# Opening LayerNorm transposes: regrouping them on the tensor engine and sharing their PSUM evacuation between the scalar and vector engines

A Trainium2 kernel in raw Bass for eight cores, reviewed for correctness before it was run.

## The reference

~~~python
import numpy as np
import jax
import jax.numpy as jnp
def _softmax(x, axis=-1):
    return jax.nn.softmax(x, axis=axis)
def _gelu(x):
    return jax.nn.gelu(x, approximate=True)
def _silu(x):
    return jax.nn.silu(x)
def _sigmoid(x):
    return jax.nn.sigmoid(x)
def _layernorm(x, axis=-1, eps=1e-5):
    m = jnp.mean(x, axis=axis, keepdims=True)
    v = jnp.var(x, axis=axis, keepdims=True)
    return (x - m) / jnp.sqrt(v + eps)
def _scatter_add(tgt, idx, src, axis=0):
    return tgt.at[idx].add(src)
def _segment_sum(src, seg, n):
    return jax.ops.segment_sum(src, seg, n)
kernel_name = 'mk_seq_preln_d1_jaxref_1024_c8040d'
def setup_inputs(seed: int = 0):
    np.random.seed(seed)
    _w = jnp.asarray
    def _L0_attn_setup():
        import jax, jax.numpy as jnp
        import numpy as np
        HEAD = 8
        BLOCK = 64
        D_MODEL = 1024
        key = jax.random.key(seed)
        ks = jax.random.split(key, 9)
        d = D_MODEL
        s = 0.02
        return {'src': jax.random.normal(ks[0], (4, 4096, d), dtype=jnp.float32), 'Wq': jax.random.normal(ks[1], (d, d), dtype=jnp.float32) * s, 'bq': jax.random.normal(ks[2], (d,), dtype=jnp.float32) * s, 'Wk': jax.random.normal(ks[3], (d, d), dtype=jnp.float32) * s, 'bk': jax.random.normal(ks[4], (d,), dtype=jnp.float32) * s, 'Wv': jax.random.normal(ks[5], (d, d), dtype=jnp.float32) * s, 'bv': jax.random.normal(ks[6], (d,), dtype=jnp.float32) * s, 'Wo': jax.random.normal(ks[7], (d, d), dtype=jnp.float32) * s, 'bo': jax.random.normal(ks[8], (d,), dtype=jnp.float32) * s}
    _L0_attn_in = _L0_attn_setup()
    def _L0_ffn_setup():
        import jax, jax.numpy as jnp
        import numpy as np
        import math
        BETA = 0.9
        THRESHOLD = 1.0
        NUM_STEPS = 5
        ALPHA = 2.0
        @jax.custom_vjp
        def spike_fn(u):
            return (u > 0).astype(u.dtype)
        def _spike_fwd(u):
            return (spike_fn(u), u)
        def _spike_bwd(u, g):
            s = jnp.pi / 2.0 * ALPHA * u
            return (g * (ALPHA / 2.0) / (1.0 + s * s),)
        spike_fn.defvjp(_spike_fwd, _spike_bwd)
        key = jax.random.key(seed)
        k1, k2, k3 = jax.random.split(key, 3)
        n_embd = 1024
        x = jax.random.normal(k1, (4, 2048, n_embd), dtype=jnp.float32)
        W_fc = jax.random.normal(k2, (4 * n_embd, n_embd), dtype=jnp.float32) / math.sqrt(n_embd)
        W_proj = jax.random.normal(k3, (n_embd, 4 * n_embd), dtype=jnp.float32) / math.sqrt(4 * n_embd)
        return {'x': x, 'W_fc': W_fc, 'W_proj': W_proj}
    _L0_ffn_in = _L0_ffn_setup()
    _d = {
        "L0_attn_src": _L0_attn_in["src"],
        "L0_attn_Wq": _L0_attn_in["Wq"],
        "L0_attn_bq": _L0_attn_in["bq"],
        "L0_attn_Wk": _L0_attn_in["Wk"],
        "L0_attn_bk": _L0_attn_in["bk"],
        "L0_attn_Wv": _L0_attn_in["Wv"],
        "L0_attn_bv": _L0_attn_in["bv"],
        "L0_attn_Wo": _L0_attn_in["Wo"],
        "L0_attn_bo": _L0_attn_in["bo"],
        "L0_ffn_W_fc": _L0_ffn_in["W_fc"],
        "L0_ffn_W_proj": _L0_ffn_in["W_proj"],
    }
    _x0 = _d["L0_attn_src"]
    _d["L0_attn_src"] = jax.random.normal(jax.random.fold_in(jax.random.key(seed), 1), (8, 2048, 1024), dtype=_x0.dtype)
    del _x0
    return _d
def reference(L0_attn_src, L0_attn_Wq, L0_attn_bq, L0_attn_Wk, L0_attn_bk, L0_attn_Wv, L0_attn_bv, L0_attn_Wo, L0_attn_bo, L0_ffn_W_fc, L0_ffn_W_proj):
    def _L0_attn_ref(src, Wq, bq, Wk, bk, Wv, bv, Wo, bo):
        import jax, jax.numpy as jnp
        import numpy as np
        HEAD = 8
        BLOCK = 64
        D_MODEL = 1024
        B, S, D = src.shape
        H, bs = (HEAD, BLOCK)
        dk = D // H
        nb = S // bs
        q = (src @ Wq + bq).reshape(B, nb, bs, H, dk)
        k = (src @ Wk + bk).reshape(B, nb, bs, H, dk)
        v = (src @ Wv + bv).reshape(B, nb, bs, H, dk)
        scores = jnp.einsum('bnqhd,bnkhd->bhnqk', q, k) * dk ** (-0.5)
        probs = jax.nn.softmax(scores, axis=-1)
        out = jnp.einsum('bhnqk,bnkhd->bnqhd', probs, v).reshape(B, S, D)
        return out @ Wo + bo
    def _L0_ffn_ref(x, W_fc, W_proj):
        import jax, jax.numpy as jnp
        import numpy as np
        import math
        BETA = 0.9
        THRESHOLD = 1.0
        NUM_STEPS = 5
        ALPHA = 2.0
        @jax.custom_vjp
        def spike_fn(u):
            return (u > 0).astype(u.dtype)
        def _spike_fwd(u):
            return (spike_fn(u), u)
        def _spike_bwd(u, g):
            s = jnp.pi / 2.0 * ALPHA * u
            return (g * (ALPHA / 2.0) / (1.0 + s * s),)
        spike_fn.defvjp(_spike_fwd, _spike_bwd)
        h = jnp.square(jax.nn.relu(jnp.einsum('bsd,fd->bsf', x, W_fc)))
        y = jnp.einsum('bsf,df->bsd', h, W_proj)
        def step(mem, _):
            reset = jax.lax.stop_gradient(spike_fn(mem - THRESHOLD))
            mem_new = BETA * mem + y - reset * THRESHOLD
            spk = spike_fn(mem_new - THRESHOLD)
            return (mem_new, spk)
        mem0 = jnp.zeros_like(y)
        _, spks = jax.lax.scan(step, mem0, None, length=NUM_STEPS)
        return jnp.sum(spks, axis=0) / NUM_STEPS
    x = L0_attn_src
    x = x + _L0_attn_ref(_layernorm(x, axis=-1), L0_attn_Wq, L0_attn_bq, L0_attn_Wk, L0_attn_bk, L0_attn_Wv, L0_attn_bv, L0_attn_Wo, L0_attn_bo)
    x = x + _L0_ffn_ref(_layernorm(x, axis=-1), L0_ffn_W_fc, L0_ffn_W_proj)
    return x
~~~

## The kernel before

This version passed the check below.

~~~python
from contextlib import ExitStack
import numpy as np
import concourse.bass as bass
import concourse.mybir as mybir
from concourse.bass_utils import run_bass_kernel_spmd
F32 = mybir.dt.float32
BF16 = mybir.dt.bfloat16
ALU = mybir.AluOpType
AX = mybir.AxisListType
ACT = mybir.ActivationFunctionType
T = 2048
D = 1024
F = 4096
DKS = float(128 ** (-0.5))
EPS = 1e-5
BETA = 0.9
THRESHOLD = 1.0
NUM_STEPS = 5
def spikes(y):
    f = np.float32
    mem, total = f(0.0), 0
    for _ in range(NUM_STEPS):
        reset = f(THRESHOLD) if mem - f(THRESHOLD) > 0 else f(0.0)
        mem = f(f(f(BETA) * mem) + y) - reset
        total += bool(mem - f(THRESHOLD) > 0)
    return total
def spike_levels():
    levels = []
    for k in range(1, NUM_STEPS + 1):
        lo, hi = np.float32(0.0), np.float32(4.0)
        while np.nextafter(lo, hi) < hi:
            mid = np.float32((np.float64(lo) + np.float64(hi)) / 2)
            if spikes(mid) >= k:
                hi = mid
            else:
                lo = mid
        levels.append(float(lo))
    return levels
def qk_keys(p, heads=range(8)):
    return [(kind, p, h) for h in heads for kind in "qk"]
def v_keys(p):
    return [("v", p, tt, half) for half in range(2) for tt in range(4)]
EARLY_UP = 21
def block_keys(b):
    if b == -1:
        return qk_keys(0)
    if b == 0:
        return qk_keys(1, range(4)) + v_keys(0) + qk_keys(1, range(4, 8)) + v_keys(1)
    if b < 3:
        return qk_keys(b + 1) + v_keys(b + 1)
    return [("up", 0, fc) for fc in range(EARLY_UP)]
BY_BLOCKS = (0, 3)
FIRST_SCORES = (-1, 10)
def scores_four(b, s):
    if (b, s) == FIRST_SCORES:
        return 0, 0
    return (b, s // 8) if b >= 0 and s in (0, 8) and (b, s) != (0, 0) else None
def softmax_pair(b, s):
    slots = [0, 4, 8, 12 if b == 0 else 11]
    return slots.index(s) if b >= 0 and s in slots else None
def turn_p_pair(b, s):
    slots = [2, 6, 10, 14 if b == 0 else 13] if b in BY_BLOCKS else [5, 9, 14, 17]
    return slots.index(s) if b >= 0 and s in slots else None
def values_four(b, s):
    slots = [16, 24] if b == 0 else [14 if b in BY_BLOCKS else 13, 18]
    return slots.index(s) if b >= 0 and s in slots else None
HALVED = 3
WARM, WARM_ASK, WARM_AGAIN = 30, 7, 6
def main_order():
    keys = []
    for b in range(-1, 4):
        keys += block_keys(b)
        if b >= 0:
            keys += [("o", b, tt, half) for tt in range(4) for half in range(2)]
    keys += [("up", 0, fc) for fc in range(EARLY_UP, 32)]
    for t in range(1, 4):
        keys += [("up", t, fc) for fc in range(32)]
    return {k: n for n, k in enumerate(keys)}
LN_STATS, LN_RSTD, LN_SCALE, LN_BLOCKS = 0, 1, 2, 3
EARLY_TURNS = (8, 11, 13, 15)
def ln_unit(b, s, step):
    if b == -1:
        return 4 + EARLY_TURNS.index(s - step + 3) if s - step + 3 in EARLY_TURNS else None
    first, apart = (13, 4) if b == 0 else (3, 4)
    n, rest = divmod(s - first - step, apart)
    return 4 * (b + 2) + n if b <= 2 and rest == 0 and 0 <= n < 4 else None
def ln_turn(b, s):
    return ln_unit(b, s, 3) if b == -1 else None
BY_DMA = 8
LAST = [(2, 0, 512), (2, 512, 512), (3, 0, 512), (3, 512, 256), (3, 768, 256)]
def turn_order():
    keys = [("x", 0)]
    for b in range(-1, 4):
        for s in range(len(block_keys(b))):
            if (i := ln_turn(b, s)) is not None:
                keys.append(("x", i))
            if b not in BY_BLOCKS and (j := turn_p_pair(b, s)) is not None:
                keys.append(("pt", b, j))
    return {k: n for n, k in enumerate(keys)}
def build_nc():
    nc = bass.Bass("TRN2", target_bir_lowering=False)
    x_h = nc.dram_tensor("x", [T, D], F32, kind="ExternalInput").ap()
    wq_h = nc.dram_tensor("Wq", [8, 128, 1024], F32, kind="ExternalInput").ap()
    wk_h = nc.dram_tensor("Wk", [8, 128, 1024], F32, kind="ExternalInput").ap()
    wv_h = nc.dram_tensor("Wv", [2, 128, 4096], F32, kind="ExternalInput").ap()
    wo_h = nc.dram_tensor("Wo", [128, 8192], F32, kind="ExternalInput").ap()
    bias_h = nc.dram_tensor("bqkv", [128, 24], F32, kind="ExternalInput").ap()
    bo_h = nc.dram_tensor("bo", [D], F32, kind="ExternalInput").ap()
    w1_h = nc.dram_tensor("Wfc", [8, 128, 4096], F32, kind="ExternalInput").ap()
    w2_h = nc.dram_tensor("Wpr", [8, 128, 4096], F32, kind="ExternalInput").ap()
    out_h = nc.dram_tensor("out", [T, D], F32, kind="ExternalOutput").ap()
    x2_h = nc.dram_tensor("x2", [T, D], F32, kind="Internal").ap()
    ctx = ExitStack()
    e = ctx.enter_context
    base = (nc.sbuf_base + 63) // 64 * 64
    def at(name, offset, cols, dtype):
        return nc.alloc_sbuf_tensor_at(name, [128, cols], dtype, offset=base + offset)
    W1A, WQ, WK, WV, WO = 0, 49152, 65536, 81920, 98304
    WORK = 114688
    wq_sb = at("wq_sb", WQ, 8192, BF16)
    wk_sb = at("wk_sb", WK, 8192, BF16)
    wv_sb = at("wv_sb", WV, 8192, BF16)
    wo_sb = at("wo_sb", WO, 8192, BF16)
    xnt = [at(f"xnt_{i}", WORK + 8192 * i, 4096, BF16) for i in range(2)]
    q_sb = at("q_sb", WORK + 16384, 4096, BF16)
    k_sb = at("k_sb", WORK + 24576, 4096, BF16)
    V_AT, ATTN_AT = WORK + 32768, WORK + 40960
    v_sb = at("v_sb", V_AT, 4096, BF16)
    attn_sb = at("attn_sb", ATTN_AT, 4096, BF16)
    p_sb = [at(f"p_sb_{i}", WORK + 57344 + 1024 * i, 512, BF16) for i in range(2)]
    pt_sb = [at(f"pt_sb_{i}", WORK + a, 512, BF16) for i, a in enumerate([59392, 60416, 58368, 96256])]
    bo_sb = at("bo_sb", WORK + 61440, 1024, F32)
    h_sb = [at(f"h_sb_{i}", WORK + 1024 * i, 512, BF16) for i in range(32)]
    xn2t = at("xn2t", WORK + 49152, 4096, BF16)
    blk = [at("blk_0", W1A + 32768, 4096, BF16), at("blk_1", WORK, 4096, BF16),
           at("blk_2", WORK + 57344, 4096, BF16)]
    w1_at = [W1A + 8192 * i for i in range(6)] + [WQ, WQ + 8192]
    w2_at = [WK, WK + 8192, WV, WV + 8192, V_AT, ATTN_AT, WO, WO + 8192]
    w1_sb = [at(f"w1_sb_{i}", a, 4096, BF16) for i, a in enumerate(w1_at)]
    w2_sb = [at(f"w2_sb_{i}", a, 4096, BF16) for i, a in enumerate(w2_at)]
    xs = [at(f"xs_{i}", W1A + 32768 + 4096 * i, 1024, F32) for i in range(4)]
    xl = [at(f"xl_{i}", WORK + 65536 + 4096 * i, 1024, F32) for i in range(2)]
    xr = [at(f"xr_{i}", WORK + 73728 + 4096 * i, 1024, F32) for i in range(4)]
    xn = [at(f"xn_{i}", WORK + 90112 + 2048 * i, 1024, BF16) for i in range(2)]
    e_sb = at("e_sb", WORK + 94208, 512, F32)
    acc_sb = at("acc_sb", WORK + 94208, 1024, BF16)
    SMALL = WORK + 97280
    ident = at("ident", SMALL, 128, BF16)
    bias_sb = at("bias_sb", SMALL + 256, 24, F32)
    bqs_sb = at("bqs_sb", SMALL + 352, 8, F32)
    eps_sb = at("eps_sb", SMALL + 384, 1, F32)
    stat = [at(f"stat_{i}", SMALL + 416 + 64 * i, 12, F32) for i in range(2)]
    mv = [at(f"mv_{i}", SMALL + 544 + 32 * i, 2, F32) for i in range(2)]
    lnv = [at(f"lnv_{i}", SMALL + 608 + 32 * i, 1, F32) for i in range(2)]
    rstd = [at(f"rstd_{i}", SMALL + 672 + 32 * i, 1, F32) for i in range(2)]
    nmax = at("nmax", SMALL + 736, 8, F32)
    ssum = at("ssum", SMALL + 768, 8, F32)
    rsum = at("rsum", SMALL + 800, 8, F32)
    table_sb = at("table_sb", SMALL + 832, 1, F32)
    ps_m = [e(nc.psum_tensor(f"ps_m{i}", [128, 512], F32)) for i in range(3)]
    ps_t = e(nc.psum_tensor("ps_t", [128, 1024], BF16))
    ps_y = [e(nc.psum_tensor(f"ps_y{i}", [128, 1024], F32)) for i in range(2)]
    ps_s = ps_y[0]
    ps_v = ps_y[1]
    ps_x = [None] + [y.bitcast(BF16) for y in (ps_y[0][:, 512:1024], ps_v[:, 0:512], ps_v[:, 512:1024])]
    def sem(name):
        return e(nc.semaphore(name))
    ld_xr = [sem(f"ld_xr{i}") for i in range(4)]
    ld_xs = [sem(f"ld_xs{i}") for i in range(4)]
    ld_xl = [sem(f"ld_xl{i}") for i in range(2)]
    ld_bias, ld_bo, ld_wo = sem("ld_bias"), sem("ld_bo"), sem("ld_wo")
    ld_wq = [sem(f"ld_wq{i}") for i in range(8)]
    ld_wk = [sem(f"ld_wk{i}") for i in range(8)]
    ld_wv = [sem(f"ld_wv{i}") for i in range(2)]
    ld_w1 = [sem(f"ld_w1{i}") for i in range(8)]
    ld_w2 = [sem(f"ld_w2{i}") for i in range(8)]
    st_x2 = [sem(f"st_x2{i}") for i in range(4)]
    st_out = [sem(f"st_out{i}") for i in range(4)]
    st_last = sem("st_last")
    full_m = [sem(f"full_m{i}") for i in range(3)]
    free_m = [sem(f"free_m{i}") for i in range(3)]
    full_t, free_t = sem("full_t"), sem("free_t")
    full_x, free_x = sem("full_x"), sem("free_x")
    ve_blk = sem("ve_blk")
    ld_turn = [sem(f"ld_turn{i}") for i in range(2)]
    full_s, free_s = sem("full_s"), sem("free_s")
    full_v, free_v = sem("full_v"), sem("free_v")
    full_y, free_y = sem("full_y"), sem("free_y")
    ac_ln, ac_rstd, ac_exp = sem("ac_ln"), sem("ac_rstd"), sem("ac_exp")
    ve_var, ve_xn, ve_p, ve_sq = sem("ve_var"), sem("ve_xn"), sem("ve_p"), sem("ve_sq")
    ve_pt = sem("ve_pt")
    ve_bqs, ve_eps, ve_out = sem("ve_bqs"), sem("ve_eps"), sem("ve_out")
    ve_c = sem("ve_c")
    gp_id, ve_zero, pe_warm = sem("gp_id"), sem("ve_zero"), sem("pe_warm")
    main_no = main_order()
    turn_no = turn_order()
    levels = spike_levels()
    def bank(key):
        return ps_m[main_no[key] % 3]
    def filled(key):
        return full_m[main_no[key] % 3], main_no[key] // 3 + 1
    def emptied(key):
        return free_m[main_no[key] % 3], main_no[key] // 3 + 1
    def p_buffer(p, j):
        return p_sb[0 if p in BY_BLOCKS else j % 2]
    def pt_buffer(p, j):
        return pt_sb[j if p in BY_BLOCKS else j % 2]
    def p_turned(p, j):
        if p in BY_BLOCKS:
            return ve_pt, 4 * BY_BLOCKS.index(p) + j + 1
        return free_t, turn_no[("pt", p, j)] + 1
    def scores_at(p, bl):
        return (bl % 2, bl // 2) if p in BY_BLOCKS else (bl // 4, bl % 4)
    def values_bank(h):
        return ps_v if h % 4 < 2 else ps_s
    def last_bank(piece):
        tt, first, n = piece
        return ps_m[0][:, 0:n] if piece == LAST[-1] else ps_y[tt % 2][:, first:first + n]
    def ln_source(i):
        if i < 4:
            return xr[i], (ld_xr[i], 16)
        if i < 8:
            return xs[i - 4], (ld_xs[i - 4], 16)
        return xl[i % 2], (ld_xl[i % 2], 64 * ((i - 8) // 2 + 1))
    def turned(i):
        return (full_x, i) if 1 <= i <= 3 else (full_t, turn_no[("x", i)] + 1)
    def turned_copied(i):
        return (free_x, i) if 1 <= i <= 3 else (free_t, turn_no[("x", i)] + 1)
    def turn_bank(i):
        return ps_x[i] if 1 <= i <= 3 else ps_t[:]
    def ln_tile(n):
        return xnt[n % 2] if n < 4 else xn2t
    def tokens(turned_tile, c, first, n):
        return turned_tile[:].rearrange("p (i c t) -> p i c t", i=4, c=8)[:, first:first + n, c, :]
    def tile_turned(n):
        if n < 2:
            return turned_copied(4 * n + 3)
        return ld_turn[n % 2], 256 * (n // 2)
    def blocks_of(n):
        return blk[0 if n < 4 else 1 if n == 4 else 2]
    def tensor_program(E):
        def turn_free(key):
            if turn_no[key] > 0:
                E.wait_ge(free_t, turn_no[key])
        def turn_x(i):
            E.wait_ge(ve_xn, i + 1)
            if i == 0:
                E.wait_ge(gp_id, 2)
            if i == 0 or i > 3:
                turn_free(("x", i))
            for c in range(8):
                m = E.transpose(turn_bank(i)[:, c * 128:(c + 1) * 128],
                                xn[i % 2][:, c * 128:(c + 1) * 128], ident[:])
            m.then_inc(turned(i)[0], 1)
        def main_free(key):
            if main_no[key] >= 3:
                E.wait_ge(free_m[main_no[key] % 3], main_no[key] // 3)
        def q_or_k(key):
            kind, p, h = key
            w_sb, loaded = (wq_sb, ld_wq) if kind == "q" else (wk_sb, ld_wk)
            if h == 0 and kind == "q":
                E.wait_ge(*tile_turned(p))
            if p == 0:
                E.wait_ge(loaded[h], 16)
            main_free(key)
            for c in range(8):
                k0 = h * 1024 + c * 128
                m = E.matmul(bank(key)[:], w_sb[:, k0:k0 + 128], tokens(xnt[p % 2], c, 0, 4),
                             start=(c == 0), stop=(c == 7))
            m.then_inc(filled(key)[0], 1)
        def q_or_k_half(key, half):
            kind, _, h = key
            w_sb, loaded = (wq_sb, ld_wq) if kind == "q" else (wk_sb, ld_wk)
            if half == 0:
                E.wait_ge(loaded[h], 16)
            if key == ("q", 0, 0):
                E.wait_ge(*turned_copied(2 * half))
                E.wait_ge(*turned_copied(2 * half + 1))
            for c in range(8):
                k0 = h * 1024 + c * 128
                m = E.matmul(bank(key)[:, half * 256:(half + 1) * 256], w_sb[:, k0:k0 + 128],
                             tokens(xnt[0], c, 2 * half, 2), start=(c == 0), stop=(c == 7))
            return m
        def v_group(key):
            _, p, tt, half = key
            if p == 0:
                E.wait_ge(ld_wv[half], 16)
            main_free(key)
            for c in range(8):
                k0 = half * 4096 + c * 512
                m = E.matmul(bank(key)[:],
                             xnt[p % 2][:, tt * 1024 + c * 128:tt * 1024 + (c + 1) * 128],
                             wv_sb[:, k0:k0 + 512], start=(c == 0), stop=(c == 7))
            m.then_inc(filled(key)[0], 1)
        def o_group(key):
            _, p, tt, half = key
            if tt == 0 and half == 0:
                E.wait_ge(free_v, 8 * p + 8)
                if p == 0:
                    E.wait_ge(ld_wo, 16 * 8)
            main_free(key)
            for h in range(8):
                k0 = h * 1024 + half * 512
                m = E.matmul(bank(key)[:], attn_sb[:, h * 512 + tt * 128:h * 512 + (tt + 1) * 128],
                             wo_sb[:, k0:k0 + 512], start=(h == 0), stop=(h == 7))
            m.then_inc(filled(key)[0], 1)
        def up_group(key):
            _, t, fc = key
            if fc == 0:
                E.wait_ge(*tile_turned(4 + t))
            if t == 0 and fc % 4 == 0:
                E.wait_ge(ld_w1[fc // 4], 16 * 4)
            main_free(key)
            for c in range(8):
                k0 = (fc % 4) * 1024 + c * 128
                m = E.matmul(bank(key)[:], w1_sb[fc // 4][:, k0:k0 + 128],
                             tokens(xn2t, c, 0, 4),
                             start=(c == 0), stop=(c == 7))
            m.then_inc(filled(key)[0], 1)
        def main(key):
            if key[0] in "qk":
                q_or_k(key)
            elif key[0] == "v":
                v_group(key)
            elif key[0] == "o":
                o_group(key)
            else:
                up_group(key)
        def scores(p, f):
            if f == 0 and p > 0:
                E.wait_ge(free_v, 8 * p)
            if p + f > 0:
                E.wait_ge(free_s, 4 * p + 2 * f)
            for h in range(4 * f, 4 * f + 4):
                E.wait_ge(*emptied(("q", p, h)))
                E.wait_ge(*emptied(("k", p, h)))
                for bl in sorted(range(8), key=lambda bl: scores_at(p, bl)):
                    half, col = scores_at(p, bl)
                    s0 = (h % 4) * 256 + col * 64
                    m = E.matmul(
                        ps_s[half * 64:half * 64 + 64, s0:s0 + 64],
                        q_sb[:, h * 512 + bl * 64:h * 512 + (bl + 1) * 64],
                        k_sb[:, h * 512 + bl * 64:h * 512 + (bl + 1) * 64],
                        start=True, stop=True)
                if h % 2 == 1:
                    m.then_inc(full_s, 1)
        def turn_p(p, j):
            E.wait_ge(ve_p, 4 * p + j + 1)
            turn_free(("pt", p, j))
            for i in range(4):
                m = E.transpose(ps_t[:, i * 128:(i + 1) * 128],
                                p_buffer(p, j)[:, i * 128:(i + 1) * 128], ident[:])
            m.then_inc(full_t, 1)
        def values(p, f):
            E.wait_ge(*p_turned(p, 2 * f + 1))
            E.wait_ge(*emptied(("v", p, 3, f)))
            if p + f > 0:
                E.wait_ge(free_v, 8 * p + 4 * f)
            E.wait_ge(free_s, 4 * p + 4)
            for h in range(4 * f, 4 * f + 4):
                for bl in range(8):
                    kb = (bl % 2) * 64
                    pt = pt_buffer(p, h // 2)[kb:kb + 64, :]
                    if p in BY_BLOCKS:
                        probs = pt.rearrange("p (b g t) -> p g b t", b=2, g=8)[:, (h % 2) * 4 + bl // 2, :, :]
                    else:
                        p0 = (h % 2) * 256 + (bl % 4) // 2 * 128 + (bl // 4) * 64
                        probs = pt[:, p0:p0 + 64]
                    o0 = (bl % 2) * 512 + (h % 2) * 256 + (bl // 2) * 64
                    v0 = (bl // 2) * 1024 + h * 128
                    m = E.matmul(values_bank(h)[:, o0:o0 + 64], v_sb[kb:kb + 64, v0:v0 + 128],
                                 probs, start=True, stop=True)
                if h % 2 == 1:
                    m.then_inc(full_v, 1)
        def y_free(t, tt):
            n = 4 * t + tt
            if n < 2:
                E.wait_ge(free_v, 32)
            else:
                E.wait_ge(free_y, n - 1)
        def down_step(out, t, tt, fc, first, n):
            if tt == 0 and first == 0:
                E.wait_ge(ve_sq, 32 * t + fc + 1)
                if t == 0 and fc % 4 == 0:
                    E.wait_ge(ld_w2[fc // 4], 16 * 4 if fc < 16 else 16)
            k0 = (fc % 4) * 1024 + first
            return E.matmul(out,
                            h_sb[fc][:, tt * 128:(tt + 1) * 128],
                            w2_sb[fc // 4][:, k0:k0 + n], start=(fc == 0), stop=(fc == 31))
        E.wait_ge(ve_zero, 1)
        for i in range(WARM):
            m = E.matmul(ps_m[2][:], attn_sb[:, 0:128], attn_sb[:, 0:512], start=True, stop=True)
            if i == WARM_ASK:
                m.then_inc(pe_warm, 1)
        turn_x(0)
        turn_x(1)
        for _ in range(WARM_AGAIN):
            E.matmul(ps_m[2][:], attn_sb[:, 0:128], attn_sb[:, 0:512], start=True, stop=True)
        for s, key in enumerate(block_keys(-1)[:HALVED]):
            q_or_k_half(key, 0)
            if s < 2:
                turn_x(2 + s)
        for b in range(-1, 4):
            for s, key in enumerate(block_keys(b)):
                if (i := ln_turn(b, s)) is not None:
                    turn_x(i)
                if b not in BY_BLOCKS and (j := turn_p_pair(b, s)) is not None:
                    turn_p(b, j)
                if (which := scores_four(b, s)) is not None:
                    scores(*which)
                if (f := values_four(b, s)) is not None:
                    values(b, f)
                if b == -1 and s < HALVED:
                    q_or_k_half(key, 1).then_inc(filled(key)[0], 1)
                else:
                    main(key)
            if b >= 0:
                for tt in range(4):
                    for half in range(2):
                        main(("o", b, tt, half))
        for fc in range(EARLY_UP, 32):
            main(("up", 0, fc))
        for t in range(4):
            if t > 0:
                for fc in range(32):
                    main(("up", t, fc))
            for tt in range(4):
                y_free(t, tt)
                if t == 3 and tt >= 2:
                    for piece in (piece for piece in LAST if piece[0] == tt):
                        if piece == LAST[-1]:
                            E.wait_ge(free_m[0], sum(n % 3 == 0 for n in main_no.values()))
                        for fc in range(32):
                            m = down_step(last_bank(piece), t, tt, fc, *piece[1:])
                        m.then_inc(full_y, 1)
                    continue
                for fc in range(32):
                    for half in range(2):
                        m = down_step(ps_y[tt % 2][:, half * 512:(half + 1) * 512],
                                      t, tt, fc, half * 512, 512)
                m.then_inc(full_y, 1)
    def scalar_program(E):
        def ln_rstd(i):
            E.wait_ge(ve_var, i + 1)
            E.activation(lnv[i % 2][:], mv[i % 2][:, 1:2], ACT.Ln,
                         bias=eps_sb[:, 0:1]).then_inc(ac_ln, 1)
            E.wait_ge(ac_ln, i + 1)
            E.activation(rstd[i % 2][:], lnv[i % 2][:], ACT.Exp, scale=-0.5).then_inc(ac_rstd, 1)
        def turn_copy(i):
            E.wait_ge(*turned(i))
            E.copy(ln_tile(i // 4)[:, i % 4 * 1024:(i % 4 + 1) * 1024],
                   turn_bank(i)).then_inc(turned_copied(i)[0], 1)
        def main(key):
            E.wait_ge(*filled(key))
            if key[0] == "q":
                h = key[2]
                if key == ("q", 0, 0):
                    E.wait_ge(ve_bqs, 1)
                    E.wait_ge(ld_bias, 16)
                m = E.activation(q_sb[:, h * 512:(h + 1) * 512], bank(key)[:], ACT.Identity,
                                 bias=bqs_sb[:, h:h + 1], scale=DKS)
            elif key[0] == "k":
                h = key[2]
                m = E.activation(k_sb[:, h * 512:(h + 1) * 512], bank(key)[:], ACT.Identity,
                                 bias=bias_sb[:, 8 + h:9 + h])
            elif key[0] == "v":
                v0 = key[2] * 1024 + key[3] * 512
                m = E.copy(v_sb[:, v0:v0 + 512], bank(key)[:])
            else:
                m = E.activation(h_sb[key[2]][:], bank(key)[:], ACT.Relu)
            m.then_inc(emptied(key)[0], 1)
        def exps(p, j):
            E.wait_ge(free_s, 4 * p + j + 1)
            E.activation(e_sb[:], e_sb[:], ACT.Exp).then_inc(ac_exp, 1)
        def store_x2(p, tt):
            for half in range(2):
                E.wait_ge(*emptied(("o", p, tt, half)))
            j = 4 * p + tt
            E.dma_start(out=x2_h[j * 128:(j + 1) * 128, :], in_=xr[tt][:]).then_inc(st_x2[tt], 16)
        def value_copy(p, h):
            E.wait_ge(full_v, 4 * p + h // 2 + 1)
            src = bass.AP(values_bank(h)[:].tensor, (h % 2) * 256,
                          [[1024, 128], [512, 2], [64, 4], [1, 64]])
            dst = bass.AP(attn_sb[:].tensor, h * 512, [[4096, 128], [64, 2], [128, 4], [1, 64]])
            E.activation(dst, src, ACT.Identity,
                         bias=bias_sb[:, 16 + h:17 + h]).then_inc(free_v, 1)
        E.dma_start(out=bias_sb[:], in_=bias_h).then_inc(ld_bias, 16)
        E.wait_ge(ve_eps, 1)
        E.activation(table_sb[:], eps_sb[:], ACT.Ln)
        ln_rstd(0)
        ln_rstd(1)
        turn_copy(0)
        turn_copy(1)
        ln_rstd(2)
        ln_rstd(3)
        turn_copy(2)
        turn_copy(3)
        for b in range(-1, 4):
            for s, key in enumerate(block_keys(b)):
                if (i := ln_turn(b, s)) is not None:
                    turn_copy(i)
                if (f := values_four(b, s)) is not None:
                    value_copy(b, 4 * f)
                    value_copy(b, 4 * f + 1)
                if (i := ln_unit(b, s, LN_RSTD)) is not None:
                    ln_rstd(i)
                if b < 1 or key[0] != "v":
                    main(key)
                if f is not None:
                    value_copy(b, 4 * f + 2)
                    value_copy(b, 4 * f + 3)
                if (j := softmax_pair(b, s)) is not None:
                    exps(b, j)
            if b >= 0:
                for tt in range(4):
                    store_x2(b, tt)
        for fc in range(EARLY_UP, 32):
            main(("up", 0, fc))
        for t in range(4):
            if t > 0:
                for fc in range(32):
                    main(("up", t, fc))
            if t < 3:
                i = 20 + 4 * t
                for j in range(4):
                    ln_rstd(i + j)
    def vector_program(E):
        steps = 0
        def chained(instruction):
            nonlocal steps
            steps += 1
            instruction.then_inc(ve_c, 1)
            return steps
        def ln_stats(i):
            src, loaded = ln_source(i)
            E.wait_ge(*loaded)
            chained(E.bn_stats(stat[i % 2][:, 0:6], src[:, 0:512]))
            n = chained(E.bn_stats(stat[i % 2][:, 6:12], src[:, 512:1024]))
            E.wait_ge(ve_c, n)
            E.bn_aggr(mv[i % 2][:], stat[i % 2][:]).then_inc(ve_var, 1)
        def ln_scale(i):
            src, _ = ln_source(i)
            E.wait_ge(ac_rstd, i + 1)
            if 2 <= i < BY_DMA + 2:
                E.wait_ge(*turned(i - 2))
            elif i >= BY_DMA + 2:
                E.wait_ge(ve_blk, i - 2 - BY_DMA + 1)
            E.tensor_scalar(xn[i % 2][:], src[:], mv[i % 2][:, 0:1], rstd[i % 2][:, 0:1],
                            ALU.subtract, ALU.mult).then_inc(ve_xn, 1)
        def ln_blocks(i):
            n, u = divmod(i, 4)
            if u == 0 and n in (3, 6, 7):
                E.wait_ge(*tile_turned(n - 1))
            E.wait_ge(ve_xn, i + 1)
            dst = blocks_of(n)[:].rearrange("p (a c u t) -> p c a u t", a=4, c=8, u=4)
            E.transpose(dst[:, :, :, u, :],
                        xn[i % 2][:].rearrange("p (c a t) -> p c a t", c=8, a=4)).then_inc(ve_blk, 1)
        def softmax_shift(p, j):
            s8 = ps_s[:, j % 2 * 512:(j % 2 + 1) * 512].rearrange("p (g k) -> p g k", g=8)
            E.wait_ge(full_s, 4 * p + j + 1)
            c = chained(E.tensor_reduce(nmax[:], s8, AX.X, ALU.max, negate=True))
            E.wait_ge(ve_c, c)
            E.tensor_tensor(e_sb[:].rearrange("p (g k) -> p g k", g=8), s8,
                            nmax[:].unsqueeze(2).broadcast_to([128, 8, 64]),
                            ALU.add).then_inc(free_s, 1)
        def softmax_scale(p, j):
            e8 = e_sb[:].rearrange("p (g k) -> p g k", g=8)
            E.wait_ge(ac_exp, 4 * p + j + 1)
            c = chained(E.tensor_reduce(ssum[:], e8, AX.X, ALU.add))
            E.wait_ge(ve_c, c)
            c = chained(E.reciprocal(rsum[:], ssum[:]))
            E.wait_ge(ve_c, c)
            if p in BY_BLOCKS and j > 0:
                E.wait_ge(*p_turned(p, j - 1))
            if p == 1 and j == 1:
                E.wait_ge(full_v, 4)
            E.tensor_tensor(p_buffer(p, j)[:].rearrange("p (g k) -> p g k", g=8), e8,
                            rsum[:].unsqueeze(2).broadcast_to([128, 8, 64]),
                            ALU.mult).then_inc(ve_p, 1)
        def p_turn(p, j):
            blocks = p_buffer(p, j)[:].rearrange("p (g b t) -> p g b t", g=8, b=2)
            turned = pt_buffer(p, j)[:].rearrange("p (b g t) -> p g b t", b=2, g=8)
            if p > 0:
                E.wait_ge(full_v, 4 * p)
            E.wait_ge(ve_p, 4 * p + j + 1)
            c = chained(E.transpose(turned, blocks))
            E.wait_ge(ve_c, c)
            for r in range(4):
                half, to = r % 2, r // 2 * 2 + 1 - r % 2
                m = E.transpose(turned[32 * to:32 * to + 32, :, half, :],
                                blocks[32 * r:32 * r + 32, :, 1 - half, :])
            m.then_inc(ve_pt, 1)
        def p_copy(p, j):
            E.wait_ge(full_t, turn_no[("pt", p, j)] + 1)
            E.tensor_copy(pt_buffer(p, j)[:], ps_t[:, 0:512]).then_inc(free_t, 1)
        def v_copy(key):
            _, p, tt, half = key
            E.wait_ge(*filled(key))
            v0 = tt * 1024 + half * 512
            E.tensor_copy(v_sb[:, v0:v0 + 512], bank(key)[:]).then_inc(emptied(key)[0], 1)
        def add_bo(p, tt):
            E.wait_ge(ld_xr[tt], 16 * (p + 1))
            if p == 0 and tt == 0:
                E.wait_ge(ld_bo, 16)
            return chained(E.tensor_tensor(xr[tt][:], xr[tt][:], bo_sb[:], ALU.add))
        def o_add(p, tt, added):
            E.wait_ge(ve_c, added)
            for half in range(2):
                key = ("o", p, tt, half)
                hs = slice(half * 512, (half + 1) * 512)
                E.wait_ge(*filled(key))
                E.tensor_tensor(xr[tt][:, hs], bank(key)[:], xr[tt][:, hs],
                                ALU.add).then_inc(emptied(key)[0], 1)
        def square(t, fc):
            E.wait_ge(*emptied(("up", t, fc)))
            E.tensor_tensor(h_sb[fc][:], h_sb[fc][:], h_sb[fc][:], ALU.mult).then_inc(ve_sq, 1)
        def spike_count(y, acc, x, before, last):
            if before > 0:
                E.wait_ge(ve_out, before)
            c = chained(E.tensor_single_scalar(acc, y, levels[0], ALU.is_gt))
            for level in levels[1:]:
                E.wait_ge(ve_c, c)
                m = E.scalar_tensor_tensor(acc, y, level, acc, ALU.is_gt, ALU.add)
                if level != levels[-1]:
                    c = chained(m)
            m.then_inc(free_y, 1)
            E.wait_ge(free_y, last)
            E.scalar_tensor_tensor(x, acc, 1.0 / NUM_STEPS, x, ALU.mult,
                                   ALU.add).then_inc(ve_out, 1)
        def outputs(t, tt):
            n = 4 * t + tt
            E.wait_ge(full_y, n + 1)
            E.wait_ge(ld_xr[tt], 16 * (5 + t))
            spike_count(ps_y[tt % 2][:], acc_sb[:], xr[tt][:], n, n + 1)
        E.memset(eps_sb[:], EPS).then_inc(ve_eps, 1)
        E.memset(attn_sb[:, 0:512], 0.0).then_inc(ve_zero, 1)
        ln_stats(0)
        ln_stats(1)
        ln_scale(0)
        ln_scale(1)
        ln_stats(2)
        ln_stats(3)
        ln_scale(2)
        ln_scale(3)
        E.wait_ge(ld_bias, 16)
        E.tensor_single_scalar(bqs_sb[:], bias_sb[:, 0:8], DKS, ALU.mult).then_inc(ve_bqs, 1)
        for b in range(-1, 4):
            keys = block_keys(b)
            added = {}
            for s, key in enumerate(keys):
                if (j := softmax_pair(b, s)) is not None:
                    softmax_shift(b, j)
                if (j := turn_p_pair(b, s)) is not None:
                    if b in BY_BLOCKS:
                        p_turn(b, j)
                    else:
                        p_copy(b, j)
                if (i := ln_unit(b, s, LN_SCALE)) is not None:
                    ln_scale(i)
                if b >= 0 and (i := ln_unit(b, s, LN_BLOCKS)) is not None:
                    ln_blocks(i)
                if (i := ln_unit(b, s, LN_STATS)) is not None:
                    ln_stats(i)
                if s > 0 and (j := softmax_pair(b, s - 1)) is not None:
                    softmax_scale(b, j)
                if b > 0 and key[0] == "v":
                    v_copy(key)
                if b == 3 and s > 0:
                    square(0, s - 1)
                if b >= 0 and s >= len(keys) - 4:
                    tt = s - (len(keys) - 4)
                    added[tt] = add_bo(b, tt)
            if b == 3:
                square(0, EARLY_UP - 1)
            if b >= 0:
                for tt in range(4):
                    o_add(b, tt, added[tt])
        for fc in range(EARLY_UP, 32):
            square(0, fc)
        for t in range(4):
            if t > 0:
                outputs(t - 1, 3)
                for fc in range(32):
                    square(t, fc)
            if t < 3:
                i = 20 + 4 * t
                ln_stats(i)
                ln_stats(i + 1)
                for j in (i, i + 1):
                    ln_scale(j)
                    ln_blocks(j)
                ln_stats(i + 2)
                outputs(t, 0)
                ln_scale(i + 2)
                ln_blocks(i + 2)
                ln_stats(i + 3)
                ln_scale(i + 3)
                ln_blocks(i + 3)
            else:
                outputs(t, 0)
            outputs(t, 1)
            if t < 3:
                outputs(t, 2)
        for n, (tt, first, cols) in enumerate(LAST):
            cs = slice(first, first + cols)
            E.wait_ge(full_y, 15 + n)
            E.wait_ge(ld_xr[tt], 16 * 8)
            spike_count(last_bank((tt, first, cols)), acc_sb[:, cs], xr[tt][:, cs],
                        max(14, 13 + n if n < 4 else 16), 15 + n)
    def gpsimd_program(E):
        def w_load(dst, src, done):
            E.dma_start(out=dst, in_=src).then_inc(done, 16)
        def store_out(t, tt):
            j = 4 * t + tt
            E.wait_ge(ve_out, j + 1)
            E.dma_start(out=out_h[j * 128:(j + 1) * 128, :], in_=xr[tt][:]).then_inc(st_out[tt], 16)
        def w_pieces(dst, src, done):
            for j in range(src.shape[1] // 1024):
                w_load(dst[:, j * 1024:(j + 1) * 1024], src[:, j * 1024:(j + 1) * 1024], done)
        def w1_load(i):
            w_pieces(w1_sb[i], w1_h[i], ld_w1[i])
        def w2_load(i):
            if i < 4:
                w_pieces(w2_sb[i], w2_h[i], ld_w2[i])
            else:
                w_load(w2_sb[i][:], w2_h[i], ld_w2[i])
        E.iota(ident[:], [[1, 128]], base=0, channel_multiplier=-1,
               allow_small_or_imprecise_dtypes=True).then_inc(gp_id, 1)
        E.wait_ge(gp_id, 1)
        E.tensor_single_scalar(ident[:], ident[:], 0.0, ALU.is_equal).then_inc(gp_id, 1)
        E.wait_ge(pe_warm, 1)
        for h in range(8):
            hs = slice(h * 1024, (h + 1) * 1024)
            if h >= 2:
                E.wait_ge(ld_wq[h - 2], 16)
            w_load(wq_sb[:, hs], wq_h[h], ld_wq[h])
            if h >= 2:
                E.wait_ge(ld_wk[h - 2], 16)
            w_load(wk_sb[:, hs], wk_h[h], ld_wk[h])
        for half in range(2):
            E.wait_ge(ld_wk[6 + half], 16)
            w_load(wv_sb[:, half * 4096:(half + 1) * 4096], wv_h[half], ld_wv[half])
        E.wait_ge(*filled(("v", 0, 0, 0)))
        w_pieces(wo_sb, wo_h, ld_wo)
        E.wait_ge(*filled(("q", 1, 4)))
        w1_load(0)
        E.wait_ge(*filled(("v", 1, 0, 0)))
        w1_load(1)
        E.wait_ge(*filled(("q", 2, 0)))
        w1_load(5)
        E.wait_ge(*filled(("q", 2, 4)))
        w1_load(2)
        E.wait_ge(*filled(("v", 2, 0, 0)))
        w1_load(3)
        E.wait_ge(*tile_turned(3))
        w1_load(4)
        E.wait_ge(*filled(("q", 3, 7)))
        w1_load(6)
        w1_load(7)
        E.wait_ge(*filled(("k", 3, 7)))
        w2_load(0)
        w2_load(1)
        E.wait_ge(*filled(("v", 3, 3, 1)))
        w2_load(2)
        w2_load(3)
        E.wait_ge(full_v, 16)
        w2_load(4)
        E.wait_ge(*filled(("o", 3, 3, 1)))
        w2_load(5)
        w2_load(6)
        w2_load(7)
        for t in range(3):
            for tt in range(4):
                store_out(t, tt)
    def sync_program(E):
        def rows(src, j):
            return src[j * 128:(j + 1) * 128, :]
        def xl_load(i):
            n, u = divmod(i, 4)
            if i >= 10:
                E.wait_ge(ve_xn, i - 1)
            src = (x_h if n < 4 else x2_h)[n % 4 * 512:(n % 4 + 1) * 512, :]
            if n >= 4:
                for tt in range(4):
                    E.wait_ge(st_x2[tt], 16 * (n - 3))
            for g in range(4):
                r = 128 * g + 32 * u
                E.dma_start(out=xl[i % 2][32 * g:32 * g + 32, :],
                            in_=src[r:r + 32, :]).then_inc(ld_xl[i % 2], 16)
        def xr_load(k, tt):
            src = rows(x_h, 4 * k + tt) if k < 4 else rows(x2_h, 4 * (k - 4) + tt)
            if 0 < k < 5:
                E.wait_ge(st_x2[tt], 16 * k)
            elif k > 4:
                E.wait_ge(st_out[tt], 16 * (k - 4))
            E.dma_start(out=xr[tt][:], in_=src).then_inc(ld_xr[tt], 16)
        def turn_tile(n):
            E.wait_ge(ve_blk, 4 * n + 4 - BY_DMA)
            if n < 4:
                E.wait_ge(*filled(("v", n - 2, 3, 1)))
            elif n > 4:
                E.wait_ge(*filled(("up", n - 5, 31)))
            dst = ln_tile(n)
            for i in range(4):
                for a in range(4):
                    E.dma_start(out=dst[32 * a:32 * a + 32, i * 1024:(i + 1) * 1024],
                                in_=blocks_of(n)[32 * i:32 * i + 32, a * 1024:(a + 1) * 1024]
                                ).then_inc(ld_turn[n % 2], 16)
        for tt in range(4):
            xr_load(0, tt)
        for i in range(4):
            E.wait_ge(ld_wk[i + 1], 16)
            E.dma_start(out=xs[i][:], in_=rows(x_h, 4 + i)).then_inc(ld_xs[i], 16)
        E.wait_ge(ld_wv[1], 16)
        E.dma_start(out=bo_sb[:], in_=bass.AP(bo_h.tensor, 0, [[0, 128], [1, 1024]])).then_inc(ld_bo, 16)
        xl_load(8)
        xl_load(9)
        for b in range(3):
            for i in (4 * b + 10, 4 * b + 11):
                xl_load(i)
            if b > 0:
                for tt in range(4):
                    xr_load(b, tt)
            for i in (4 * b + 12, 4 * b + 13):
                xl_load(i)
            turn_tile(b + 2)
        for tt in range(4):
            xr_load(3, tt)
        xl_load(22)
        xr_load(4, 0)
        E.wait_ge(ld_w2[7], 16)
        for tt in range(1, 4):
            xr_load(4, tt)
        xl_load(23)
        turn_tile(5)
        for t in range(1, 4):
            if t < 3:
                for i in (4 * t + 20, 4 * t + 21):
                    xl_load(i)
            for tt in range(4):
                xr_load(4 + t, tt)
            if t < 3:
                for i in (4 * t + 22, 4 * t + 23):
                    xl_load(i)
                turn_tile(5 + t)
        for tt in range(2):
            E.wait_ge(ve_out, 13 + tt)
            E.dma_start(out=rows(out_h, 12 + tt), in_=xr[tt][:]).then_inc(st_last, 16)
        for n, (tt, first, cols) in enumerate(LAST):
            cs = slice(first, first + cols)
            E.wait_ge(ve_out, 15 + n)
            E.dma_start(out=rows(out_h, 12 + tt)[:, cs], in_=xr[tt][:, cs]).then_inc(st_last, 16)
        for tt in range(4):
            E.wait_ge(st_out[tt], 16 * 3)
        E.wait_ge(st_last, 16 * 7)
    with nc.Block() as block:
        @block.tensor
        def _(E):
            tensor_program(E)
        @block.vector
        def _(E):
            vector_program(E)
        @block.scalar
        def _(E):
            scalar_program(E)
        @block.gpsimd
        def _(E):
            gpsimd_program(E)
        @block.sync
        def _(E):
            sync_program(E)
    ctx.close()
    return nc
_NC_CACHE = None
def get_nc():
    global _NC_CACHE
    if _NC_CACHE is None:
        _NC_CACHE = build_nc()
    return _NC_CACHE
def kernel(L0_attn_src, L0_attn_Wq, L0_attn_bq, L0_attn_Wk, L0_attn_bk,
           L0_attn_Wv, L0_attn_bv, L0_attn_Wo, L0_attn_bo,
           L0_ffn_W_fc, L0_ffn_W_proj):
    nc = get_nc()
    def f32(a):
        return np.asarray(a, dtype=np.float32)
    def whole(a):
        return np.ascontiguousarray(a)
    x = f32(L0_attn_src)
    def by_head(w):
        return whole(f32(w).reshape(8, 128, 8, 128).transpose(2, 1, 0, 3).reshape(8, 128, 1024))
    wv = f32(L0_attn_Wv).reshape(8, 128, 2, 512).transpose(2, 1, 0, 3).reshape(2, 128, 4096)
    wo = f32(L0_attn_Wo).reshape(8, 128, 1024).transpose(1, 0, 2).reshape(128, 8192)
    bias = np.stack([f32(b).reshape(8, 128) for b in (L0_attn_bq, L0_attn_bk, L0_attn_bv)])
    w1 = f32(L0_ffn_W_fc).reshape(8, 4, 128, 8, 128).transpose(0, 4, 1, 3, 2).reshape(8, 128, 4096)
    w2 = f32(L0_ffn_W_proj).reshape(1024, 8, 4, 128).transpose(1, 3, 2, 0).reshape(8, 128, 4096)
    common = {
        "Wq": by_head(L0_attn_Wq),
        "Wk": by_head(L0_attn_Wk),
        "Wv": whole(wv),
        "Wo": whole(wo),
        "bqkv": whole(bias.transpose(2, 0, 1).reshape(128, 24)),
        "bo": whole(f32(L0_attn_bo)),
        "Wfc": whole(w1),
        "Wpr": whole(w2),
    }
    in_maps = [dict(common, x=whole(x[c])) for c in range(8)]
    res = run_bass_kernel_spmd(nc, in_maps, core_ids=list(range(8)))
    return np.stack([res.results[c]["out"] for c in range(8)], axis=0)
~~~

## The change

The start of the kernel turns four normalised row tiles of x through the tensor engine and copies them into `xnt[0]` before the first Q and K projections can finish. The change issues the transposes of tiles 2 and 3 together, after the first halves of the first two projections, so the tensor engine does not wait early for the vector engine's scaling. It also moves the copy of tile 3 from the scalar engine to the vector engine, so the last two evacuations run side by side from different PSUM banks.

~~~diff
--- before.py
+++ after.py
@@ -397,10 +397,11 @@
         for _ in range(WARM_AGAIN):
             E.matmul(ps_m[2][:], attn_sb[:, 0:128], attn_sb[:, 0:512], start=True, stop=True)
         for s, key in enumerate(block_keys(-1)[:HALVED]):
             q_or_k_half(key, 0)
-            if s < 2:
-                turn_x(2 + s)
+            if s == 1:
+                turn_x(2)
+                turn_x(3)
         for b in range(-1, 4):
             for s, key in enumerate(block_keys(b)):
                 if (i := ln_turn(b, s)) is not None:
                     turn_x(i)
@@ -493,9 +494,8 @@
         turn_copy(1)
         ln_rstd(2)
         ln_rstd(3)
         turn_copy(2)
-        turn_copy(3)
         for b in range(-1, 4):
             for s, key in enumerate(block_keys(b)):
                 if (i := ln_turn(b, s)) is not None:
                     turn_copy(i)
@@ -641,8 +641,10 @@
         ln_stats(2)
         ln_stats(3)
         ln_scale(2)
         ln_scale(3)
+        E.wait_ge(*turned(3))
+        E.tensor_copy(ln_tile(0)[:, 3 * 1024:4 * 1024], turn_bank(3)).then_inc(turned_copied(3)[0], 1)
         E.wait_ge(ld_bias, 16)
         E.tensor_single_scalar(bqs_sb[:], bias_sb[:, 0:8], DKS, ALU.mult).then_inc(ve_bqs, 1)
         for b in range(-1, 4):
             keys = block_keys(b)
~~~

## The check

The check is the build for the chip, then a run in the instruction-level simulator with its race detector on. The run must end, and the outputs must be finite and agree with the reference within bounds. The ways it can end:

A. it passes
B. a data race: two accesses to the same memory (SBUF, PSUM or DRAM) that nothing orders, a PSUM bank conflict among them
C. a semaphore race: a wait that different increments can meet, or an increment or clear that is not ordered with a wait and can change what the wait sees
D. deadlock or hang: instructions wait on each other for ever, whether the build finds the cycle, the simulator stops, or the run times out
E. NaN or inf turns up in an output or on the way
F. wrong values: finite, but they differ from the reference by more than the check allows
G. a read of memory that was never written or still holds another tile's data, or an access out of bounds
H. the build refuses the kernel: no space, an operand or instruction that the hardware rules do not allow, or a check of the builder such as low-precision accumulation
I. the chip stops the program with an error

## The review, before the run

**Progress.** The vector engine now blocks on `E.wait_ge(*turned(3))`, which is `full_x >= 3`.
- The tensor engine reaches `turn_x(3)` after the first halves of ("q",0,0) and ("k",0,0). These need `ld_wq[0]`, `ld_wk[0]`, `free_t >= 1` and `free_x >= 1`.
- `turn_x(2)` and `turn_x(3)` need `ve_xn >= 3` and `>= 4`. Both come from `ln_scale(2)` and `ln_scale(3)`, which the vector program issues before its new wait.
- Those scales need `ac_rstd` up to 4, and the scalar engine issues `ln_rstd(3)` before `turn_copy(2)`.
- `ve_bqs` now comes later, but only `main(("q",0,0))` on the scalar engine needs it, after the second half has filled. There is no cycle.

**PSUM.** `turn_bank(2)` is `ps_v[:, 0:512]` and `turn_bank(3)` is `ps_v[:, 512:1024]`, viewed as bf16. Each is one 2 KiB bank, so the scalar and vector reads touch different banks. Tensor work in flight uses `ps_m`, or `turn_bank(3)` (by `turn_x(3)`) while the scalar engine reads `turn_bank(2)`. The banks are written again by `values`, after the tensor engine has waited for all three copies.

**SBUF.** The vector copy writes `xnt[0]` columns 3072–4095 and the scalar copy writes 2048–3071. The half-0 matmuls read columns 0–2047. `xn[0]` and `xn[1]` are rewritten by `ln_scale(4)` and `ln_scale(5)` only after `turned(2)` and `turned(3)`. All are safe.

**Shapes and dtypes.** The copy is [128,1024] bf16 PSUM to bf16 SBUF. A PSUM read may have any aligned dtype. Values are unchanged.

**Counts.** `full_x` is raised three times, by the tensor engine alone. `free_x` is still raised three times, so `free_x >= 3` is reachable and implies that every copy is done.

**Order of the `free_x` increments.** This place deserves the least trust. `turned_copied(i)` returns `(free_x, i)`, so value i is taken to mean that copies 1 to i are done. That held while the scalar engine made all three copies in program order. Now the scalar engine raises it for tiles 1 and 2, and the vector engine for tile 3.

- `free_x >= 1` in half 0 is safe. The tensor engine passes it before issuing `turn_x(3)`, so the vector increment cannot have happened.
- In half 1 of ("q",0,0) the code waits `E.wait_ge(*turned_copied(2 * half))`, which is `free_x >= 2`, and then `free_x >= 3`. Both transposes were issued earlier, and nothing orders `turn_copy(2)` against the vector copy.
- Starting from 1, the value 2 can be reached by the scalar increment (tile 2 copied) or by the vector increment (tile 3 copied, tile 2 not). The wait has two possible meanings.

The data is still protected, because the following `free_x >= 3` needs all three increments before any matmul reads columns 2048–4095. That rules out wrong values and a data race. A detector that checks whether a wait names a fixed set of increments would still object to `free_x >= 2`.

The rest of the kernel avoids this pattern. `free_m` and `free_t` are also raised by two engines, but the tensor engine waits for one evacuation before the next fill, so their increments are ordered. Semaphores with several unordered DMAs, such as `ld_w1` at 64 and `ld_wo` at 128, are waited on only at the total. A separate semaphore for the vector copy, or a single wait at 3, would remove the ambiguity.

The remaining case for a pass is a detector that treats the weak wait as harmless because the total wait follows at once.

A 27%, B 3%, C 64%, D 2%, E 0.5%, F 1%, G 1%, H 1%, I 0.5%.

Forecast: C

## The result

The version failed with a semaphore race.

~~~text
SemaphoreRace: PE (I-248) waits for semaphore $165 free_x >= 2, which can be met by Activation (I-5754) (incremented it to 2) and also by DVE (I-4541) (incremented it to 3): on hardware the wait may pass after either.
~~~

## The repair

A later version passed the same check. Against the failing version:

~~~diff
--- before.py
+++ after.py
@@ -188,7 +188,7 @@
     full_y, free_y = sem("full_y"), sem("free_y")
     ac_ln, ac_rstd, ac_exp = sem("ac_ln"), sem("ac_rstd"), sem("ac_exp")
     ve_var, ve_xn, ve_p, ve_sq = sem("ve_var"), sem("ve_xn"), sem("ve_p"), sem("ve_sq")
-    ve_pt = sem("ve_pt")
+    ve_pt, ve_x3 = sem("ve_pt"), sem("ve_x3")
     ve_bqs, ve_eps, ve_out = sem("ve_bqs"), sem("ve_eps"), sem("ve_out")
     ve_c = sem("ve_c")
     gp_id, ve_zero, pe_warm = sem("gp_id"), sem("ve_zero"), sem("pe_warm")
@@ -225,7 +225,9 @@
     def turned(i):
         return (full_x, i) if 1 <= i <= 3 else (full_t, turn_no[("x", i)] + 1)
     def turned_copied(i):
-        return (free_x, i) if 1 <= i <= 3 else (free_t, turn_no[("x", i)] + 1)
+        if i == 3:
+            return ve_x3, 1
+        return (free_x, i) if 1 <= i <= 2 else (free_t, turn_no[("x", i)] + 1)
     def turn_bank(i):
         return ps_x[i] if 1 <= i <= 3 else ps_t[:]
     def ln_tile(n):
~~~

## Which parts matter

Each of these was run through the same check:

- only the part of the repair at lines 191 to 191 (from `ve_pt = sem("ve_pt")`) of the failing version: failed with a semaphore race, as before

## Why

**The fault.** The change moves the copy of tile 3 to the vector engine but leaves it on the scalar engine's counter:

`E.tensor_copy(ln_tile(0)[:, 3 * 1024:4 * 1024], turn_bank(3)).then_inc(turned_copied(3)[0], 1)`

In the failing version `turned_copied` returns `(free_x, i) if 1 <= i <= 3`. It treats `free_x` as an ordered count, where value i means that the copies of tiles 1 to i are done. That held when one engine made copies 1, 2 and 3 in program order. Now the scalar engine raises `free_x` for tiles 1 and 2, and the vector engine raises it for tile 3.

**How the message comes about.**
- The tensor engine passes `free_x >= 1` in half 0 of ("q", 0, 0). It does so before it issues `turn_x(2)` and `turn_x(3)`, which now follow half 0 of ("k", 0, 0).
- Those transposes raise `full_x` to 2 and then 3. The scalar engine's `turn_copy(2)` waits for 2 and the vector copy waits for 3. Neither copy waits for the other.
- Half 1 of ("q", 0, 0) runs `E.wait_ge(*turned_copied(2 * half))`, which is `free_x >= 2`. It is the only wait for that value in the code, so it is the one the tool names.
- From 1, either increment can make the value 2. In the simulated run Activation raised it to 2 and DVE to 3. Nothing fixes that order, hence "on hardware the wait may pass after either".

**The repair.** The line that cures it is in `turned_copied`: `if i == 3:` with `return ve_x3, 1`. The vector copy's increment and the tensor engine's wait both go through this helper, so both move to `ve_x3` together. `ve_x3` then has one increment and one value to wait for. `free_x` is left with two increments, both by the scalar engine in program order, so `free_x >= 2` again means that tile 2 is copied.

The line `ve_pt, ve_x3 = sem("ve_pt"), sem("ve_x3")` only creates the semaphore. Run alone, it failed with a semaphore race as before. It is needed because the helper uses the name, but it orders nothing. Narrowing the range to `1 <= i <= 2` has no effect of its own, since i = 3 has already returned.

The repair removes a real ambiguity in what the wait means and does not hide it from the checker. It does not fix wrong data, because none could be read: the next wait, `E.wait_ge(*turned_copied(2 * half + 1))`, asked for `free_x >= 3`, and only three increments exist.

**What has nothing to do with it.** Grouping `turn_x(2)` and `turn_x(3)` stays in the version that passed. The vector copy's place in the vector program, its PSUM bank and its SBUF columns also stay.

**Not settled.** No run shows the helper change without the declaration; it would use an undefined name. Dropping the wait at 2 and keeping only the wait at 3 should also remove the ambiguity, but that is not run. Nor is the vector copy with the old transpose order; by the code it would race too, since nothing there orders the two copies either.

## On a chip

By the code, this instance would do no harm on a chip: if `free_x >= 2` passed on the vector increment, the tensor engine would still stop at `free_x >= 3` before any matmul reads columns 2048–4095 of `xnt[0]`, and 3 needs all three copies. The early pass itself could happen, as the tool message says. No hardware run is shown.

## The review in hindsight

The review forecast C and named the exact wait, `free_x >= 2` in half 1 of ("q",0,0), with the two engines that could meet it. The deciding step was asking what each value of the counter means once two engines raise it: "Starting from 1, the value 2 can be reached by the scalar increment (tile 2 copied) or by the vector increment (tile 3 copied, tile 2 not)."

It kept that apart from the question of data. It showed that the following `free_x >= 3` protects the read, which ruled out B and F without ruling out C. It also cleared `free_x >= 1`, because the tensor engine passes that wait before it issues `turn_x(3)`.

Of its two proposed remedies, the separate semaphore is the one that later passed. The single wait at 3 is not run.

## What to carry to other kernels

When a piece of work moves to another engine, look at every semaphore it raises. If a wait asks for an intermediate value, make sure that each increment counted up to that value is ordered before each increment beyond it; program order on one engine gave that order before the move. The passing version gives the moved work its own semaphore and moves the wait for that work to it as well; a wait left at the old total would never be met. The Trainium skill's page "DMA: Bandwidth & Descriptors" gives a like rule for DMAs in flight: one semaphore per in-flight slot, because a later one's increments can fill an earlier one's count.
